# A change to a kernel

A Trainium2 kernel in Tile for eight cores. Each change is traced through the code before it is run; then its result is given, and at the end why.

## The inputs

From the reference program:

~~~python
kernel_name = 'mk_seq_preln_d1_jaxref_r8_d3fe8d'
~~~

The reference program's inputs, by name, type and shape, before any split over the cores:

~~~text
L0_attn_x: bfloat16 [2, 2048, 128]
L0_attn_Wq: bfloat16 [128, 128]
L0_attn_bq: bfloat16 [128]
L0_attn_Wk: bfloat16 [128, 128]
L0_attn_bk: bfloat16 [128]
L0_attn_Wv: bfloat16 [128, 1024]
L0_attn_bv: bfloat16 [1024]
L0_attn_gamma: bfloat16 [128]
L0_attn_beta: bfloat16 [128]
L0_ffn_Wg: bfloat16 [128, 8]
L0_ffn_bg: bfloat16 [8]
L0_ffn_W0: bfloat16 [8, 128, 512]
L0_ffn_b0: bfloat16 [8, 512]
L0_ffn_W1: bfloat16 [8, 128, 512]
L0_ffn_b1: bfloat16 [8, 512]
L0_ffn_W2: bfloat16 [8, 512, 128]
L0_ffn_b2: bfloat16 [8, 128]
~~~

## The kernel

This version passes the check below.

~~~python
import numpy as np
import concourse.bass as bass
import concourse.tile as tile
from concourse import mybir
from concourse.masks import make_identity
F32 = mybir.dt.float32
BF16 = mybir.dt.bfloat16
F16 = mybir.dt.float16
U32 = mybir.dt.uint32
AF = mybir.ActivationFunctionType
OP = mybir.AluOpType
AX = mybir.AxisListType
EPS = 1e-5
SHIFT = 7.0
def input_shard_spec():
    hp = ("core_b", "hbm")
    return {
        "L0_attn_x": ("core_a", None, None),
        "L0_attn_Wq": (None, hp),
        "L0_attn_bq": (hp,),
        "L0_attn_Wk": (None, hp),
        "L0_attn_bk": (hp,),
        "L0_attn_Wv": (None, hp),
        "L0_attn_bv": (hp,),
    }
def kernel(tc, ins, outs):
    nc = tc.nc
    x = ins["L0_attn_x"]
    out = outs[0]
    pe, dve, act, pool, sp = nc.tensor, nc.vector, nc.scalar, nc.gpsimd, nc.sync
    import contextlib
    with contextlib.ExitStack() as st:
        cst = st.enter_context(tc.sbuf_pool(name="cst", bufs=1))
        wrk = st.enter_context(tc.sbuf_pool(name="wrk", bufs=2))
        ppool = st.enter_context(tc.sbuf_pool(name="pp", bufs=6))
        psS = st.enter_context(tc.psum_pool(name="psS", bufs=2))
        psP = st.enter_context(tc.psum_pool(name="psP", bufs=1))
        xt = cst.tile([128, 16, 128], BF16, name="xt")
        xsrc = x[0].rearrange("(p n) d -> p n d", n=16)
        wk = cst.tile([128, 32], BF16, name="wk")
        wq = cst.tile([128, 32], BF16, name="wq")
        wv = cst.tile([128, 256], BF16, name="wv")
        gba = cst.tile([128, 1], BF16, name="gba")
        gbb = cst.tile([128, 1], BF16, name="gbb")
        bqr = cst.tile([1, 32], BF16, name="bqr")
        bvr = cst.tile([1, 256], BF16, name="bvr")
        xr = cst.tile([128, 2, 2, 128], BF16, name="xr")
        sp.dma_start(out=xt[:, 0:4, :], in_=xsrc[:, 0:4, :])
        sp.dma_start(out=gba[:], in_=ins["L0_attn_gamma"][:].rearrange("(p o) -> p o", o=1))
        sp.dma_start(out=wk[:], in_=ins["L0_attn_Wk"][:, :])
        sp.dma_start(out=wq[:], in_=ins["L0_attn_Wq"][:, :])
        sp.dma_start(out=xt[:, 4:8, :], in_=xsrc[:, 4:8, :])
        sp.dma_start(out=gbb[:], in_=ins["L0_attn_beta"][:].rearrange("(p o) -> p o", o=1))
        sp.dma_start(out=bqr[:], in_=ins["L0_attn_bq"][:].rearrange("(o c) -> o c", o=1))
        sp.dma_start(out=wv[:], in_=ins["L0_attn_Wv"][:, :])
        sp.dma_start(out=xt[:, 8:12, :], in_=xsrc[:, 8:12, :])
        sp.dma_start(out=xt[:, 12:16, :], in_=xsrc[:, 12:16, :])
        sp.dma_start(out=bvr[:], in_=ins["L0_attn_bv"][:].rearrange("(o c) -> o c", o=1))
        pid = sp.partition_id()
        xrows = x[0][bass.ds((pid % 4) * 512, 512), :]
        w1s = cst.tile([128, 8, 512], BF16, name="w1s")
        w0s = cst.tile([128, 8, 512], BF16, name="w0s")
        w2s = cst.tile([128, 8, 4, 128], BF16, name="w2s")
        w1b = cst.tile([128, 8, 512], BF16, name="w1b")
        w0b = cst.tile([128, 8, 512], BF16, name="w0b")
        W0, W1, W2 = ins["L0_ffn_W0"], ins["L0_ffn_W1"], ins["L0_ffn_W2"]
        wg = cst.tile([128, 8], BF16, name="wg")
        wgb = cst.tile([128, 8], BF16, name="wgb")
        b2 = cst.tile([8, 128], BF16, name="b2")
        for k in range(2):
            es = slice(4 * k, 4 * k + 4)
            for ws, wb, W in ((w1s, w1b, W1), (w0s, w0b, W0)):
                sp.dma_start(out=ws[0:127, es], in_=W[es, 0:127, :].rearrange("e d h -> d e h"))
                sp.dma_start(out=wb[0:127, es], in_=W[es, 127:128, :].rearrange("e o h -> o e h").broadcast_to([127, 4, 512]))
            if k == 0:
                sp.dma_start(out=w1s[127:128, :, :], in_=ins["L0_ffn_b1"][:, :].unsqueeze(0))
                sp.dma_start(out=w0s[127:128, :, :], in_=ins["L0_ffn_b0"][:, :].unsqueeze(0))
                sp.dma_start(out=xr[:], in_=xrows.rearrange("(h p u) d -> p h u d", h=2, u=2))
                sp.dma_start(out=wg[0:127], in_=ins["L0_ffn_Wg"][0:127, :])
                dve.memset(wgb[:], 0.0)
                sp.dma_start(out=wgb[0:127], in_=ins["L0_ffn_Wg"][127:128, :].broadcast_to([127, 8]))
                sp.dma_start(out=wg[127:128], in_=ins["L0_ffn_bg"][:].unsqueeze(0))
                sp.dma_start(out=b2[:], in_=ins["L0_ffn_b2"][:, :])
        for k in range(2):
            es = slice(4 * k, 4 * k + 4)
            sp.dma_start(out=w2s[:, es], in_=W2[es, :, :].rearrange("e (j p) d -> p e j d", p=128))
        scr = cst.tile([128, 1], F32, name="scr")
        zz = cst.tile([128, 512], BF16, name="zz")
        idb = cst.tile([128, 128], BF16, name="idb")
        idf = cst.tile([128, 128], F32, name="idf")
        amat = cst.tile([128, 128], F32, name="amat")
        gw = cst.tile([128, 128], F32, name="gw")
        wvf = cst.tile([128, 32], F32, name="wvf")
        gv = cst.tile([128, 32], F32, name="gv")
        bvs = cst.tile([1, 32], F32, name="bvs")
        ones1 = cst.tile([1, 128], F32, name="ones1")
        oneb = cst.tile([1, 1], BF16, name="oneb")
        mhalf = cst.tile([128, 8], F32, name="mhalf")
        ebase = cst.tile([128, 1], F32, name="ebase")
        mone = cst.tile([128, 1], F32, name="mone")
        vall = cst.tile([128, 16, 2, 17], F16, name="vall")
        iota = cst.tile([128, 8], F32, name="iota")
        kT = cst.tile([128, 2048], BF16, name="kT")
        qT = [cst.tile([128, 2048], BF16, name=f"qT{h}") for h in range(2)]
        xff = [cst.tile([128, 128], F32, name=f"xff{u}") for u in range(4)]
        ET = mybir.EngineType
        st.enter_context(tc.manual_schedule(engines={ET.PE, ET.Activation, ET.DVE, ET.Pool}))
        dve.memset(idb[:], 0.0)
        pool.affine_select(out=idb[:], in_=idb[:], compare_op=OP.not_equal, fill=1.0, base=0, pattern=[[-1, 128]], channel_multiplier=1)
        dve.memset(scr[:], 1.0)
        act.activation(scr[:], scr[:], AF.Exp)
        dve.memset(zz[:], 0.0)
        def warm(n, tag):
            wm = psP.tile([128, 512], F32, name="wm", tag=tag)
            for _ in range(n):
                pe.matmul(wm[:], zz[:, 0:128], zz[:], start=True, stop=True)
        warm(2, "y")
        warm(2, "h")
        dve.memset(gw[:, 32:96], 0.0)
        dve.tensor_copy(idf[:], idb[:])
        dve.tensor_scalar(amat[:], idf[:], 1.0 / 128.0, None, OP.subtract)
        KPAD = float(np.array([0x3F803F80], dtype=np.uint32).view(np.float32)[0])
        assert -4.0 * SHIFT / 32.0 == -0.875
        QPAD = float(np.array([0xBF60BF60], dtype=np.uint32).view(np.float32)[0])
        def pad(t, c0, c1, v):
            pool.memset(t[96:128, c0 * 512 : c1 * 512].bitcast(F32), v)
        pad(kT, 0, 1, KPAD)
        pad(qT[0], 0, 1, QPAD)
        pool.memset(oneb[:], 1.0)
        pool.memset(mhalf[:], -0.5)
        pool.memset(vall[:], 1.0)
        pool.memset(mone[:], -1.0)
        pool.memset(ones1[:], 1.0)
        pool.memset(ebase[:], 2.718281828459045)
        pad(qT[0], 1, 2, QPAD)
        pad(kT, 1, 4, KPAD)
        for e in range(8):
            pool.memset(iota[:, e : e + 1], float(e))
        for u in range(4):
            pool.memset(xff[u][:, 127:128], 1.0)
        gbf = cst.tile([128, 2], F32, name="gbf")
        wh = cst.tile([128, 3, 96], BF16, name="wh")
        wvh = cst.tile([128, 32], BF16, name="wvh")
        wvl = cst.tile([128, 32], BF16, name="wvl")
        wr3 = cst.tile([128, 2, 96], BF16, name="wr3")
        bq3 = cst.tile([1, 2, 96], BF16, name="bq3")
        wl = cst.tile([128, 3, 96], BF16, name="wl")
        qb = cst.tile([128, 2], F32, name="qb")
        bvb = cst.tile([128, 32], F32, name="bvb")
        xrb = cst.tile([128, 2, 2, 128], F32, name="xrb")
        xT = cst.tile([128, 2048], BF16, name="xT")
        Rb = cst.tile([96, 2048], F32, name="Rb")
        stt_ = cst.tile([128, 16, 6], F32, name="bnst")
        mv = cst.tile([128, 16, 2], F32, name="mv")
        vv = cst.tile([128, 16], F32, name="vv")
        rr = cst.tile([128, 16], F32, name="rr")
        wps = {}
        def prep_w1():
            dve.tensor_copy(gbf[:, 0:1], gba[:])
            dve.tensor_scalar(gw[:, 0:32], wk[:], gbf[:, 0:1], None, OP.mult)
            dve.tensor_scalar(gw[:, 32:128].rearrange("p (h c) -> p h c", c=48)[:, :, 0:16], wq[:].rearrange("p (h c) -> p h c", h=2), gbf[:, 0:1], None, OP.mult)
            wps["k"] = psP.tile([128, 128], F32, name="wps", tag="pv")
            pe.matmul(wps["k"][:, 0:96], amat[:], gw[:, 0:96], start=True, stop=True)
            rep = wps["k"][:, 0:96].rearrange("p (a c) -> p a c", a=3).unsqueeze(2).broadcast_to([128, 3, 3, 32])
            act.copy(wh[:].rearrange("p a (r c) -> p a r c", r=3), rep)
        def prep_w2():
            rep = wps["k"][:, 0:96].rearrange("p (a c) -> p a c", a=3).unsqueeze(2).broadcast_to([128, 3, 3, 32])
            dve.tensor_tensor(wl[:].rearrange("p a (r c) -> p a r c", r=3), rep, wh[:].rearrange("p a (r c) -> p a r c", r=3), OP.subtract)
        def prep_qb():
            pool.memset(wr3[:], 0.0)
            pool.memset(bq3[:], 0.0)
            for h in range(2):
                hs = slice(h * 16, h * 16 + 16)
                pool.tensor_copy(wr3[:, h].rearrange("p (r c) -> p r c", r=3)[:, :, hs], wq[:, hs].unsqueeze(1).broadcast_to([128, 3, 16]))
                pool.tensor_copy(bq3[:, h].rearrange("p (r c) -> p r c", r=3)[:, :, hs], bqr[:, hs].unsqueeze(1).broadcast_to([1, 3, 16]))
        def qb_mm():
            t = psP.tile([128, 2], F32, name="qbp", tag="pv")
            wps["q"] = t
            for h in range(2):
                pe.matmul(t[0:96, h : h + 1], wr3[:, h, :], gbb[:],
                          start=(h == 0), stop=False, skip_group_check=True)
                pe.matmul(t[0:96, h : h + 1], bq3[:, h, :], oneb[:],
                          start=False, stop=(h == 1), skip_group_check=True)
        def prep_qb2():
            dve.tensor_copy(qb[0:96, :], wps["q"][0:96, :])
        def prep_v():
            dve.tensor_copy(gbf[:, 1:2], gbb[:])
            dve.tensor_reduce(wvf[:], wv[:].rearrange("p (c k) -> p c k", k=8), AX.X, OP.add)
            dve.tensor_scalar(gv[:], wvf[:], gbf[:, 0:1], None, OP.mult)
            t = psP.tile([128, 32], F32, name="wvp", tag="pv")
            wps["v"] = t
            pe.matmul(t[:], amat[:], gv[:], start=True, stop=True)
        def prep_v2():
            t = wps["v"]
            dve.tensor_copy(wvh[:], t[:])
            dve.tensor_tensor(wvl[:], t[:], wvh[:], OP.subtract)
        def prep_bv():
            dve.tensor_reduce(bvs[:], bvr[:].rearrange("p (c k) -> p c k", k=8), AX.X, OP.add)
        def prep_bv2():
            t = psP.tile([128, 32], F32, name="bvp", tag="y")
            wps["b"] = t
            pe.matmul(t[:], gbf[:, 1:2].broadcast_to([128, 128]), wvf[:], start=True, stop=False)
            pe.matmul(t[:], ones1[:], bvs[:], start=False, stop=True)
        def prep_bv3():
            dve.tensor_copy(bvb[:], wps["b"][:])
            for h in range(2):
                dve.tensor_tensor(
                    xrb[:, h].rearrange("p u (a b) -> p (u a) b", b=16), xr[:, h].rearrange("p u (a b) -> p (u a) b", b=16),
                    bvb[:, h * 16 : h * 16 + 16].unsqueeze(1).broadcast_to([128, 16, 16]), OP.add)
        def stats(c, now=True):
            ns = range(4 * c, 4 * c + 4)
            cs = slice(4 * c, 4 * c + 4)
            for n in ns:
                dve.bn_stats(stt_[:, n, :], xt[:, n, :])
            for n in ns:
                dve.bn_aggr(mv[:, n, :], stt_[:, n, :])
            dve.tensor_scalar(vv[:, cs], mv[:, cs, 1], 1.0 + EPS, EPS * EPS, OP.mult, OP.add)
            if now:
                rpow(c)
        def rpow(c):
            cs = slice(4 * c, 4 * c + 4)
            pool.tensor_tensor(rr[:, cs], vv[:, cs], mhalf[:, 0:4], OP.pow)
        PT = {}
        def trans(c, eng, tag):
            th = psP.tile([128, 512], BF16, name="th", tag=tag)
            for k in range(4):
                pe.transpose(th[:, k * 128 : k * 128 + 128], xt[:, 4 * c + k, :], idb[:])
            eng(xT[:, c * 512 : c * 512 + 512], th[:])
        def rbc_mm(c, tag="h"):
            rp = psP.tile([128, 512], F32, name="rp", tag=tag)
            PT[("r", c)] = rp
            for k in range(4):
                n = 4 * c + k
                pe.transpose(rp[0:96, k * 128 : k * 128 + 128], rr[:, n : n + 1].broadcast_to([128, 96]), idf[:])
        def rbc_ev(c, eng):
            eng(Rb[:, c * 512 : c * 512 + 512], PT.pop(("r", c))[0:96, :])
        def rbc(c, eng):
            rbc_mm(c)
            rbc_ev(c, eng)
        def proj_mm(j, c, ps):
            sl = slice(c * 512, c * 512 + 512)
            pe.matmul(ps[0:96, :], wh[:, j, :], xT[:, sl], start=True, stop=False)
            pe.matmul(ps[0:96, :], wl[:, j, :], xT[:, sl], start=False, stop=True)
        def proj_tmp(c, ps):
            tmp = wrk.tile([96, 512], F32, name="ptmp", tag="ptmp", bufs=3)
            dve.tensor_tensor(tmp[:], ps[0:96, :], Rb[:, c * 512 : c * 512 + 512], OP.mult)
            return tmp
        def proj_hi(j, c, tmp, eng):
            sl = slice(c * 512, c * 512 + 512)
            if j == 0:
                (act.copy if eng is act else eng.tensor_copy)(kT[0:96, sl], tmp[:])
            elif eng is act:
                act.activation(qT[j - 1][0:96, sl], tmp[:], AF.Identity, bias=qb[0:96, j - 1 : j])
            else:
                eng.tensor_scalar(qT[j - 1][0:96, sl], tmp[:], qb[0:96, j - 1 : j], None, OP.add)
        def proj_lo(j, c, tmp, eng):
            sl = slice(c * 512, c * 512 + 512)
            if j == 0:
                eng.tensor_tensor(kT[64:96, sl], tmp[64:96, :], kT[64:96, sl], OP.subtract)
            else:
                dst = qT[j - 1][32:64, sl]
                eng.scalar_tensor_tensor(dst, tmp[32:64, :], qb[32:64, j - 1 : j], dst, OP.add, OP.subtract)
        def proj_a(j, c, tag):
            ps = psP.tile([128, 512], F32, name="pj", tag=tag)
            proj_mm(j, c, ps)
            PT[(j, c)] = proj_tmp(c, ps)
        def proj_b(j, c, hi, lo):
            tmp = PT.pop((j, c))
            proj_hi(j, c, tmp, hi)
            proj_lo(j, c, tmp, lo)
        def proj_all(j, c, tag, hi, lo):
            ps = psP.tile([128, 512], F32, name="pj", tag=tag)
            proj_mm(j, c, ps)
            tmp = proj_tmp(c, ps)
            proj_hi(j, c, tmp, hi)
            proj_lo(j, c, tmp, lo)
        def vproj(c, tag):
            vp = psP.tile([128, 8, 32], F32, name="vp", tag=tag)
            PT[("v", c)] = vp
            for k in range(8):
                n = 8 * c + k
                tsl = slice(n * 128, n * 128 + 128)
                pe.matmul(vp[:, k, :], xT[:, tsl], wvh[:], start=(k == 0), stop=False, skip_group_check=True)
                pe.matmul(vp[:, k, :], xT[:, tsl], wvl[:], start=False, stop=(k == 7), skip_group_check=True)
        def vproj_b(c):
            cs = slice(8 * c, 8 * c + 8)
            vp = PT.pop(("v", c))
            dve.tensor_tensor(vall[:, cs, :, 0:16], vp[:].rearrange("p k (h c) -> p k h c", h=2),
                              rr[:, cs].unsqueeze(2).unsqueeze(3).broadcast_to([128, 8, 2, 16]), OP.mult)
        wgf = cst.tile([128, 8], F32, name="wgf")
        b2f = cst.tile([8, 128], BF16, name="b2f")
        def prep_expert(e):
            for ws, wb in ((w1s, w1b), (w0s, w0b)):
                pool.tensor_tensor(ws[0:127, e, :], ws[0:127, e, :], wb[0:127, e, :], OP.subtract)
        def prep_gate():
            pool.tensor_tensor(wgf[:], wg[:], wgb[:], OP.subtract)
            pool.tensor_scalar(b2f[:], b2[:], 2.0, None, OP.mult)
        P_ = {}
        S_ = {}
        PV = {}
        ST = {}
        def qk(un, st, keep=0):
            hl, u = un // 2, un % 2
            s = psS.tile([128, 1024], F32, name="S", tag="S")
            if keep:
                pe.matmul(s[:, 0:keep], kT[:, 0:128], qT[0][:, 0:keep], start=True, stop=True)
            for k, (i, c) in enumerate(st):
                o = u * 1024 + c * 512
                pe.matmul(s[:, k * 512 : k * 512 + 512], kT[:, i * 128 : i * 128 + 128], qT[hl][:, o : o + 512], start=True, stop=True)
            S_[(un, tuple(st))] = s
        def ex(un, st):
            s = S_.pop((un, tuple(st)))
            p = ppool.tile([128, 1024], F16, name="p", tag="p")
            act.activation(p[:], s[:], AF.Exp, scale=0.25)
            P_[(un, tuple(st))] = p
        def pvs(un, st, stop=False):
            hl = un // 2
            first = un not in PV
            if first:
                PV[un] = psP.tile([128, 8, 17], F32, name="pvt", tag="pv")
            pv = PV[un]
            p = P_.pop((un, tuple(st)))
            for k, (i, c) in enumerate(st):
                for m in range(4):
                    pe.matmul(pv[:, c * 4 + m, :], p[:, k * 512 + m * 128 : k * 512 + m * 128 + 128], vall[:, i, hl, :],
                              start=(first and k == 0 and m == 0), stop=stop, skip_group_check=True)
        def pre_a(un):
            hl, u = un // 2, un % 2
            pv = PV.pop(un)
            rec = wrk.tile([128, 8], F32, name="rec")
            dve.reciprocal(rec[:], pv[:, :, 16])
            x1 = wrk.tile([128, 128], F32, name="x1")
            x1v = x1[:].rearrange("p (a b) -> p a b", a=8)
            dve.tensor_tensor(x1v, pv[:, :, 0:16], rec[:].unsqueeze(2).broadcast_to([128, 8, 16]), OP.mult)
            ST[un] = dict(x1=x1)
        def pre_a2(un):
            hl, u = un // 2, un % 2
            x1 = ST[un]["x1"]
            (pool if un in (1, 2) else dve).tensor_tensor(x1[:], x1[:], xrb[:, hl, u, :], OP.add)
        def pre_a3(un):
            x1 = ST[un]["x1"]
            bs = wrk.tile([128, 6], F32, name="bs")
            m2 = wrk.tile([128, 2], F32, name="m2")
            dve.bn_stats(bs[:], x1[:])
            dve.bn_aggr(m2[:], bs[:])
            ve = wrk.tile([128, 1], F32, name="ve")
            (pool if un in (1, 2) else dve).tensor_scalar(ve[:], m2[:, 1:2], EPS, None, OP.add)
            rs = wrk.tile([128, 1], F32, name="rs")
            pool.tensor_tensor(rs[:], ve[:], mhalf[:, 0:1], OP.pow)
            ST[un].update(m2=m2, rs=rs)
        def pre_b(un):
            d = ST[un]
            xn = xff[un]
            (pool if un in (1, 2) else dve).tensor_scalar(xn[:, 0:127], d["x1"][:, 0:127], d["m2"][:, 0:1], d["rs"][:], OP.subtract, OP.mult)
        def pre_c(un, tag="y"):
            d = ST[un]
            xn = xff[un]
            tp = psP.tile([128, 128], F32, name="tp", tag=tag)
            pe.transpose(tp[:], xn[:], idf[:])
            xTb = wrk.tile([128, 128], BF16, name="xTb")
            xTf = wrk.tile([128, 128], F32, name="xTf")
            dve.tensor_copy(xTb[:], tp[:])
            dve.tensor_copy(xTf[:], tp[:])
            d["xTb"], d["xTf"] = xTb, xTf
        def gate_a(un, tag="y"):
            d = ST[un]
            lg = psP.tile([128, 8], F32, name="lg", tag=tag)
            pe.matmul(lg[:], d["xTf"][:], wgf[:], start=True, stop=True)
            lgs = wrk.tile([128, 8], F32, name="lgs")
            dve.tensor_copy(lgs[:], lg[:])
            m8 = wrk.tile([128, 8], F32, name="m8")
            i8 = wrk.tile([128, 8], U32, name="i8")
            dve.max(m8[:], lgs[:])
            dve.max_index(i8[:], m8[:], lgs[:])
            d["m8"], d["i8"] = m8, i8
        def gate_b(un):
            d = ST[un]
            m8, i8 = d["m8"], d["i8"]
            df = wrk.tile([128, 1], F32, name="df")
            pool.tensor_tensor(df[:], m8[:, 1:2], m8[:, 0:1], OP.subtract)
            e_ = wrk.tile([128, 1], F32, name="ex")
            pool.tensor_tensor(e_[:], ebase[:], df[:], OP.pow)
            idx = wrk.tile([128, 2], F32, name="idx")
            pool.tensor_copy(idx[:], i8[:, 0:2])
            sm = wrk.tile([128, 1], F32, name="sm")
            pool.tensor_scalar(sm[:], e_[:], 1.0, 2.0 if un < 3 else 1.0, OP.add, OP.mult)
            w1 = wrk.tile([128, 1], F32, name="w1")
            pool.tensor_tensor(w1[:], sm[:], mone[:], OP.pow)
            w2 = wrk.tile([128, 1], F32, name="w2")
            pool.tensor_tensor(w2[:], w1[:], e_[:], OP.mult)
            c1 = wrk.tile([128, 8], F32, name="c1")
            cc = wrk.tile([128, 8], F32, name="cc")
            pool.tensor_scalar(c1[:], iota[:], idx[:, 0:1], w1[:], OP.is_equal, OP.mult)
            pool.tensor_scalar(cc[:], iota[:], idx[:, 1:2], w2[:], OP.is_equal, OP.mult)
            pool.tensor_tensor(cc[:], cc[:], c1[:], OP.add)
            ccb = wrk.tile([128, 8], BF16, name="ccb")
            pool.tensor_copy(ccb[:], cc[:])
            d["cc"], d["ccb"] = cc, ccb
        def gate_c(un, tag="y"):
            d = ST[un]
            ct = psP.tile([8, 128], BF16, name="ct", tag=tag)
            pe.transpose(ct[:], d["ccb"][:], idb[:])
            cts = wrk.tile([8, 128], BF16, name="cts")
            dve.tensor_copy(cts[:], ct[:])
            d["cts"] = cts
        def gate_d(un, tag="y"):
            d = ST[un]
            bp = psP.tile([128, 128], F32, name="bp", tag=tag)
            pe.matmul(bp[:], d["cts"][:], (b2f if un < 3 else b2)[:], start=True, stop=True)
            dve.tensor_tensor(d["x1"][:], d["x1"][:], bp[:], OP.add)
        def ffn_upg(un, e, big=False):
            d = ST[un]
            if big:
                gh = psS.tile([128, 1024], F32, name="S", tag="S")
                g, h = gh[:, 0:512], gh[:, 512:1024]
            else:
                g = psP.tile([128, 512], F32, name="g", tag="g")[:]
                h = psP.tile([128, 512], F32, name="h", tag="h")[:]
            d[("gh", e)] = (g, h)
            for j in range(4):
                pe.matmul(g[:, j * 128 : j * 128 + 128], w1s[:, e, j * 128 : j * 128 + 128], d["xTb"][:], start=(j == 0), stop=(j == 3), skip_group_check=True)
        def ffn_uph(un, e):
            d = ST[un]
            h = d[("gh", e)][1]
            for j in range(4):
                pe.matmul(h[:, j * 128 : j * 128 + 128], w0s[:, e, j * 128 : j * 128 + 128], d["xTb"][:], start=(j == 0), stop=(j == 3), skip_group_check=True)
        def ffn_nl(un, e):
            d = ST[un]
            g, h = d.pop(("gh", e))
            if un == 3:
                sl = wrk.tile([128, 512], BF16, name="sl")
                act.activation(sl[:], g, AF.Silu)
                if e % 2 == 1:
                    hc = wrk.tile([128, 512], BF16, name="hc")
                    act.copy(hc[:], h)
                    h = hc[:]
                d[("s", e)] = (sl, h)
            else:
                t = wrk.tile([128, 512], F32, name="t")
                act.activation(t[:], g, AF.Tanh, scale=0.5)
                s = wrk.tile([128, 512], F32, name="s")
                dve.scalar_tensor_tensor(s[:], t[:], 1.0, g, OP.add, OP.mult)
                d[("s", e)] = (s, h)
        def ffn_nl2(un, e):
            d = ST[un]
            s, h = d.pop(("s", e))
            uu = wrk.tile([128, 512], BF16, name="uu")
            dve.tensor_tensor(uu[:], s[:], h, OP.mult)
            d[("u", e)] = uu
        def ffn_down(un, e, tag="y"):
            d = ST[un]
            uu = d.pop(("u", e))
            y = psP.tile([128, 128], F32, name="yt", tag=tag)
            for j in range(4):
                pe.matmul(y[:], uu[:, j * 128 : j * 128 + 128], w2s[:, e, j, :], start=(j == 0), stop=(j == 3))
            d[("y", e)] = y
        def ffn_acc(un, e):
            d = ST[un]
            y = d.pop(("y", e))
            acc = d["x1"]
            if e == 7:
                acc = cst.tile([128, 128], BF16, name=f"res{un}")
                d["res"] = acc
            dve.scalar_tensor_tensor(acc[:], y[:], d["cc"][:, e : e + 1], d["x1"][:], OP.mult, OP.add)
        outr = out[:, :, :].rearrange("b s d -> (b s) d").rearrange("(r h p u) d -> h u p r d", r=8, h=2, u=2)
        def send(un):
            hl, u = un // 2, un % 2
            res = ST[un]["res"]
            ev = cst.tile([128, 8, 128], BF16, name=f"ev{un}")
            with tc.collective(replica_groups=[list(range(8))], shared_outs=[ev[:]], sems=1) as cc:
                (recv,) = cc.sems
                cc.remote_dma_broadcast_einops(ev[:], res[:], remote_sem=recv, repeat="R p f -> S p R f")
                cc.wait_inc(recv, 16, acquire=[ev[:]])
            sp.dma_start(out=outr[hl, u], in_=ev[:])
        acp, dcp = act.copy, dve.tensor_copy
        A = [[(0, 0), (1, 0)], [(2, 0), (3, 0)], [(0, 1), (1, 1)], [(2, 1), (3, 1)]]
        F = [[(i, 0), (i, 1)] for i in range(16)]
        trans(0, acp, "g")
        stats(0)
        warm(3, "h")
        prep_w1()
        trans(1, acp, "y")
        prep_qb()
        rbc(0, acp)
        stats(1)
        prep_w2()
        k0 = psS.tile([128, 1024], F32, name="S", tag="S")
        q0 = psS.tile([128, 1024], F32, name="S", tag="S")
        proj_mm(0, 0, k0[:, 0:512])
        proj_mm(1, 0, q0[:, 0:512])
        qb_mm()
        rbc_mm(1)
        warm(4, "y")
        tk = proj_tmp(0, k0[:, 0:512])
        tq = proj_tmp(0, q0[:, 0:512])
        proj_hi(0, 0, tk, act)
        prep_qb2()
        stats(2, False)
        proj_hi(1, 0, tq, act)
        proj_lo(0, 0, tk, pool)
        rpow(2)
        rbc_ev(1, acp)
        trans(2, acp, "g")
        trans(3, acp, "pv")
        proj_lo(1, 0, tq, dve)
        p1 = psP.tile([128, 512], F32, name="pj", tag="y")
        p2 = psP.tile([128, 512], F32, name="pj", tag="h")
        proj_mm(1, 1, p1)
        proj_mm(0, 1, p2)
        qk(0, A[0])
        ex(0, A[0])
        qk(0, A[1])
        rbc_mm(2, "g")
        tq = proj_tmp(1, p1)
        tk = proj_tmp(1, p2)
        p1 = psP.tile([128, 512], F32, name="pj", tag="y")
        proj_mm(0, 2, p1)
        rbc_ev(2, acp)
        ex(0, A[1])
        proj_hi(1, 1, tq, dve)
        proj_lo(1, 1, tq, dve)
        proj_hi(0, 1, tk, dve)
        proj_lo(0, 1, tk, pool)
        p2 = psP.tile([128, 512], F32, name="pj", tag="h")
        proj_mm(0, 3, p2)
        qk(0, A[2])
        ex(0, A[2])
        prep_v()
        tk = proj_tmp(2, p1)
        qk(0, A[3])
        ex(0, A[3])
        prep_v2()
        proj_hi(0, 2, tk, dve)
        proj_lo(0, 2, tk, pool)
        p1 = psP.tile([128, 512], F32, name="pj", tag="y")
        proj_mm(1, 2, p1)
        vproj(0, "pv")
        vproj_b(0)
        prep_bv()
        stats(3)
        qk(0, F[4])
        ex(0, F[4])
        tq = proj_tmp(2, p1)
        proj_hi(1, 2, tq, dve)
        proj_lo(1, 2, tq, dve)
        pvs(0, A[0])
        pvs(0, A[1])
        qk(0, F[5])
        ex(0, F[5])
        pvs(0, A[2])
        pvs(0, A[3])
        qk(0, F[6])
        ex(0, F[6])
        rbc_mm(3, "g")
        rbc_ev(3, acp)
        vproj(1, "y")
        tk = proj_tmp(3, p2)
        proj_hi(0, 3, tk, dve)
        proj_lo(0, 3, tk, pool)
        vproj_b(1)
        pad(qT[0], 2, 4, QPAD)
        prep_gate()
        pvs(0, F[4])
        qk(0, F[7])
        ex(0, F[7])
        pvs(0, F[5])
        qk(0, F[8])
        ex(0, F[8])
        pvs(0, F[6])
        qk(0, F[9])
        seq = [(un, F[i]) for un in range(4) for i in range(16)]
        ev = {}
        def at(g, f, *a):
            ev.setdefault(g, []).append((f, a))
        at(9, proj_a, 1, 3, "h")
        at(10, proj_b, 1, 3, dve, dve)
        for c in range(4):
            g = (10, 12, 14, 15)[c]
            at(g, proj_a, 2, c, "gyhg"[c])
            at(g + 1, proj_b, 2, c, dve, dve)
        at(13, prep_bv2)
        at(13, prep_bv3)
        for e in range(5):
            at(9 + e, prep_expert, e)
        at(11, pad, qT[1], 0, 4, QPAD)
        at(17, prep_expert, 5)
        at(18, prep_expert, 6)
        at(21, prep_expert, 7)
        for un in range(3):
            o = 16 * (un + 1)
            at(o, pre_a, un)
            at(o, pre_a2, un)
            at(o, pre_a3, un)
            at(o, pre_b, un)
            at(o + 3, pre_c, un)
            at(o + 4, gate_a, un)
            at(o + 4, gate_b, un)
            at(o + 10, gate_c, un)
            at(o + 12, gate_d, un)
            for e in range(8):
                at(o + 4 + 2 * e, ffn_upg, un, e)
                at(o + 4 + 2 * e, ffn_uph, un, e)
                at(o + 4 + 2 * e, ffn_nl, un, e)
                at(o + 4 + 2 * e, ffn_nl2, un, e)
                g = o + 7 + 2 * e
                at(g, ffn_down, un, e)
                at(g, ffn_acc, un, e)
            at(o + 23, send, un)
        order = (gate_c, gate_d, ffn_uph, pre_c, pre_a2, ffn_nl, pre_a3, pre_b, gate_a, gate_b, ffn_nl2, ffn_down, ffn_acc)
        for g in range(9, 64):
            evs = ev.get(g, [])
            def run(*fs):
                for f, a in evs:
                    if f in fs:
                        f(*a)
            ex(*seq[g])
            run(ffn_upg)
            if g == 9:
                pvs(*seq[7])
            pvs(*seq[g - 1], stop=(g % 16 == 0))
            run(pre_a)
            if g + 1 < 64:
                qk(*seq[g + 1], keep=256 if g < 20 else 0)
            for f in order:
                run(f)
            for f, a in evs:
                if f not in order and f not in (ffn_upg, pre_a):
                    f(*a)
        rest = [x for g in range(64, 80) for x in ev.get(g, [])]
        def rem(f, e):
            for f_, a in rest:
                if f_ is f and a[1] == e:
                    f(*a) if f is not ffn_upg else f(*a, True)
        def wsm(n):
            wm = psP.tile([128, 512], F32, name="wms", tag="pv")
            for _ in range(n):
                pe.matmul(wm[:], zz[:, 0:128], zz[:], start=True, stop=True)
        rem(ffn_upg, 6)
        rem(ffn_uph, 6)
        pvs(*seq[63], stop=True)
        pre_a(3)
        rem(ffn_nl, 6)
        pre_a2(3)
        pre_a3(3)
        rem(ffn_upg, 7)
        rem(ffn_uph, 7)
        rem(ffn_nl, 7)
        rem(ffn_down, 5)
        rem(ffn_acc, 5)
        pre_b(3)
        wsm(3)
        pre_c(3, "h")
        rem(ffn_nl2, 6)
        gate_a(3, "g")
        ffn_upg(3, 0, True)
        ffn_uph(3, 0)
        rem(ffn_down, 6)
        ffn_nl(3, 0)
        rem(ffn_nl2, 7)
        rem(ffn_acc, 6)
        gate_b(3)
        ffn_nl2(3, 0)
        rem(ffn_down, 7)
        ffn_upg(3, 1, True)
        ffn_uph(3, 1)
        rem(ffn_acc, 7)
        send(2)
        ffn_nl(3, 1)
        yt = ("y", "g", "h")
        for e in range(8):
            if e + 1 < 8:
                ffn_nl2(3, e + 1)
            ffn_down(3, e, yt[e % 3])
            if e + 2 < 8:
                ffn_upg(3, e + 2, True)
                ffn_uph(3, e + 2)
                ffn_nl(3, e + 2)
            ffn_acc(3, e)
            if e == 3:
                gate_c(3, "pv")
            if e == 4:
                gate_d(3, "pv")
        send(3)
~~~

## The check

Each version is built for the chip and then run in the instruction-level simulator with its race detector on. The run must end, and the outputs must be finite and agree with the reference within bounds. A version can fail by a data race, a semaphore race, a deadlock, NaN or inf, wrong values, a read of memory that it has not written, or a refusal by the build. The simulator fills memory that was never written with NaN and refuses most reads of bytes that still belong to an earlier tile. Tile gives a tile its slot at its first write; tiles of one tag take their slots in the order in which the code first writes them, while other ready work may be reordered; a deadlock over slots is found when the kernel is built.

## Change 1, to the kernel above

~~~diff
--- before.py
+++ after.py
@@ -100,6 +100,11 @@
         mone = cst.tile([128, 1], F32, name="mone")
         vall = cst.tile([128, 16, 2, 17], F16, name="vall")
         iota = cst.tile([128, 8], F32, name="iota")
+        okt = [cst.tile([128, 8], BF16, name=f"okt{k}") for k in range(2)]
+        gd1 = cst.tile([128, 8], BF16, name="gd1")
+        gd2 = cst.tile([128, 8], BF16, name="gd2")
+        onec = cst.tile([128, 1], BF16, name="onec")
+        idh = cst.tile([128, 128], F16, name="idh")
         kT = cst.tile([128, 2048], BF16, name="kT")
         qT = [cst.tile([128, 2048], BF16, name=f"qT{h}") for h in range(2)]
         xff = [cst.tile([128, 128], F32, name=f"xff{u}") for u in range(4)]
@@ -138,6 +143,10 @@
             pool.memset(iota[:, e : e + 1], float(e))
         for u in range(4):
             pool.memset(xff[u][:, 127:128], 1.0)
+        for u in range(2):
+            pool.memset(okt[u][:], 1.0)
+        pool.memset(onec[:], 1.0)
+        pool.tensor_copy(idh[:], idb[:])
         gbf = cst.tile([128, 2], F32, name="gbf")
         wh = cst.tile([128, 3, 96], BF16, name="wh")
         wvh = cst.tile([128, 32], BF16, name="wvh")
@@ -332,7 +341,71 @@
             x1 = wrk.tile([128, 128], F32, name="x1")
             x1v = x1[:].rearrange("p (a b) -> p a b", a=8)
             dve.tensor_tensor(x1v, pv[:, :, 0:16], rec[:].unsqueeze(2).broadcast_to([128, 8, 16]), OP.mult)
-            ST[un] = dict(x1=x1)
+            ST[un] = dict(x1=x1, rec=rec)
+        def check(un):
+            rec = ST[un]["rec"]
+            pool.tensor_scalar(gd1[:], rec[:], 1.6e-5, None, OP.is_gt)
+            pool.tensor_scalar(gd2[:], rec[:], 16.0, None, OP.is_lt)
+            pool.tensor_tensor(gd1[:], gd1[:], gd2[:], OP.mult)
+            pool.tensor_tensor(okt[un // 3][:], okt[un // 3][:], gd1[:], OP.mult)
+        def verdict(k, tag):
+            v = psP.tile([1, 8], F32, name="vd", tag=tag)
+            pe.matmul(v[:], onec[:], okt[k][:], start=True, stop=True)
+            f = cst.tile([1, 1], F32, name=f"vf{k}")
+            dve.tensor_reduce(f[:], v[:], AX.X, OP.add)
+            fi = cst.tile([1, 1], mybir.dt.int32, name=f"vi{k}")
+            dve.tensor_scalar(fi[:], f[:], 1023.5, None, OP.is_lt)
+            return nc.values_load(fi[0:1, 0:1], min_val=0, max_val=1)
+        def slow_att(un):
+            hl, u = un // 2, un % 2
+            pv = psP.tile([128, 8, 17], F32, name="pvt", tag="pv")
+            PV[un] = pv
+            for m in range(8):
+                qs = qT[hl][:, u * 1024 + m * 128 : u * 1024 + m * 128 + 128]
+                S2 = []
+                mx = wrk.tile([128, 2], F32, name="mx")
+                for half in range(2):
+                    sp_ = psS.tile([128, 1024], F32, name="S", tag="S")
+                    for k in range(2):
+                        pe.matmul(sp_[:, k * 512 : k * 512 + 512], qs, kT[:, half * 1024 + k * 512 : half * 1024 + k * 512 + 512], start=True, stop=True)
+                    dve.tensor_reduce(mx[:, half : half + 1], sp_[:], AX.X, OP.max)
+                    S2.append(sp_)
+                nm = wrk.tile([128, 1], F32, name="nm")
+                dve.tensor_tensor(nm[:], mx[:, 0:1], mx[:, 1:2], OP.max)
+                dve.tensor_scalar(nm[:], nm[:], -0.25, None, OP.mult)
+                for half in range(2):
+                    p = ppool.tile([128, 1024], F16, name="p", tag="p")
+                    act.activation(p[:], S2[half][:], AF.Exp, scale=0.25, bias=nm[:])
+                    for k in range(2):
+                        pt = psP.tile([128, 512], F16, name="pt", tag="gh"[k])
+                        for j in range(4):
+                            pe.transpose(pt[:, j * 128 : j * 128 + 128], p[:, k * 512 + j * 128 : k * 512 + j * 128 + 128], idh[:])
+                        ps = wrk.tile([128, 512], F16, name="ps")
+                        dve.tensor_copy(ps[:], pt[:])
+                        for j in range(4):
+                            i = half * 8 + k * 4 + j
+                            pe.matmul(pv[:, m, :], ps[:, j * 128 : j * 128 + 128], vall[:, i, hl, :],
+                                      start=(m == 0 and i == 0), stop=(m == 7 and i == 15), skip_group_check=True)
+        def slow(un):
+            keep = ST[un]["res"]
+            slow_att(un)
+            pre_a(un)
+            pre_a2(un)
+            pre_a3(un)
+            pre_b(un)
+            pre_c(un)
+            gate_a(un)
+            gate_b(un)
+            gate_c(un)
+            gate_d(un)
+            ST[un]["res"] = keep
+            for e in range(8):
+                ffn_upg(un, e)
+                ffn_uph(un, e)
+                ffn_nl(un, e)
+                ffn_nl2(un, e)
+                ffn_down(un, e)
+                ffn_acc(un, e)
         def pre_a2(un):
             hl, u = un // 2, un % 2
             x1 = ST[un]["x1"]
@@ -459,8 +532,9 @@
             y = d.pop(("y", e))
             acc = d["x1"]
             if e == 7:
-                acc = cst.tile([128, 128], BF16, name=f"res{un}")
-                d["res"] = acc
+                if "res" not in d:
+                    d["res"] = cst.tile([128, 128], BF16, name=f"res{un}")
+                acc = d["res"]
             dve.scalar_tensor_tensor(acc[:], y[:], d["cc"][:, e : e + 1], d["x1"][:], OP.mult, OP.add)
         outr = out[:, :, :].rearrange("b s d -> (b s) d").rearrange("(r h p u) d -> h u p r d", r=8, h=2, u=2)
         def send(un):
@@ -605,7 +679,7 @@
                 g = o + 7 + 2 * e
                 at(g, ffn_down, un, e)
                 at(g, ffn_acc, un, e)
-            at(o + 23, send, un)
+            at(o + 2, check, un)
         order = (gate_c, gate_d, ffn_uph, pre_c, pre_a2, ffn_nl, pre_a3, pre_b, gate_a, gate_b, ffn_nl2, ffn_down, ffn_acc)
         for g in range(9, 64):
             evs = ev.get(g, [])
@@ -664,7 +738,13 @@
         ffn_upg(3, 1, True)
         ffn_uph(3, 1)
         rem(ffn_acc, 7)
-        send(2)
+        fA = verdict(0, "pv")
+        with tc.If(fA != 0, preferred_fallthrough_block=False):
+            for un in range(3):
+                slow(un)
+        for un in range(3):
+            send(un)
+        check(3)
         ffn_nl(3, 1)
         yt = ("y", "g", "h")
         for e in range(8):
@@ -680,4 +760,8 @@
                 gate_c(3, "pv")
             if e == 4:
                 gate_d(3, "pv")
+            if e == 5:
+                fB = verdict(1, "pv")
+        with tc.If(fB != 0, preferred_fallthrough_block=False):
+            slow(3)
         send(3)
~~~

### Trace

1. Hunks in order.
 - Hunk 1: new `cst` tiles `okt[0..1]`, `gd1`, `gd2` [128,8] BF16, `onec` [128,1] BF16, `idh` [128,128] F16.
 - Hunk 2: Pool sets `okt` and `onec` to 1.0 and copies `idb` into `idh`.
 - Hunk 3: `pre_a` also keeps `rec`. New functions: `check` (Pool on `rec`, `okt`), `verdict` (PSUM tag given by the caller, `vf{k}`, `vi{k}`, `values_load`), `slow_att` (PSUM tags "pv", "S", "g", "h"; `pp` tag "p"; `wrk` tiles `mx`, `nm`, `ps`), and `slow` (the whole unit again).
 - Hunk 4: `ffn_acc` reuses `d["res"]` if it is present.
 - Hunk 5: `send` at `o + 23` becomes `check` at `o + 2`.
 - Hunk 6: before `ffn_nl(3, 1)` come `verdict(0, "pv")`, an `If` holding `slow(0..2)`, three `send` calls and `check(3)`.
 - Hunk 7: `verdict(1, "pv")` at e == 5, and an `If` holding `slow(3)` before `send(3)`.

2. Hunks 1 and 2. Who writes the new tiles before their first read? `okt` and `onec` are written by `pool.memset`, and `gd1` and `gd2` by the first two lines of `check`. `idh` is copied from `idb`, which `dve.memset` and `pool.affine_select` fill earlier. All are SBUF, so Pool may touch them. The growth is a few hundred bytes per partition. Closed.

3. `check`. `rec` is a `wrk` tile with two slots, written by `dve.reciprocal(rec[:], pv[:, :, 16])`. For un = 0, `pre_a` runs at g = 16 and `check` at g = 18. The next `rec` is at g = 32, in the other slot. The comparisons yield 0 or 1, exact in BF16. `okt[un // 3]` is `okt[0]` for un 0, 1, 2 and `okt[1]` for un 3. Closed.

4. `verdict`. The matmul has K = 128, M = 1, N = 8, with BF16 operands and an F32 output in tag "pv". The sum of 8 columns of 128 ones is 1024, so `is_lt 1023.5` gives 0 and the branch is skipped on good data. Is "pv" free at `verdict(0, "pv")`? Its last earlier users are the unit-3 `pvt`, read by `pre_a(3)`, and the `wms` tile of `wsm(3)`, whose matmuls are already written. It is free. A 0 verdict does not remove the branch body from the build, however; its tiles still need slots.

5. `slow_att`, operands. Scores are taken with `qs` stationary [128,128] and `kT` moving in 512 columns, so each matmul fills one bank. The F16 transpose writes an F16 `pt` through the F16 `idh`, with 128 contiguous columns; an even unit-step run that starts on a 4-byte boundary, as each does here, lands in place by the Trainium skill's PSUM page. `pv[:, m, :]` starts only at m = 0, i = 0, and later columns find clear bits and overwrite, which is the one-`first_mm` idiom. The operands are legal.

6. `slow_att`, slots of tag "S". `psS` has `bufs=2`, and each tile is 1024 F32 = 4096 B = 2 banks. Four banks go to "S" and four to the `psP` tags "y", "h", "pv", "g", so all 8 banks are in use and no third "S" slot exists. For m = 0, half 0 writes one tile and half 1 another, both appended to `S2`. The first reader that can finish with them is `act.activation(p[:], S2[half][:], AF.Exp, scale=0.25, bias=nm[:])`. Its bias `nm` needs `mx[:, 1:2]`, which is reduced from half 1. Half 0 therefore cannot be released before half 1 has been written, and both slots are needed at once.

7. Which "S" tiles are alive on entry to the first `If`? The lines before it are `ffn_upg(3, 0, True)`, `ffn_uph(3, 0)`, `ffn_nl(3, 0)`, `ffn_nl2(3, 0)`, `ffn_upg(3, 1, True)`, `ffn_uph(3, 1)`. With `big=True` each call takes `psS.tile(..., tag="S")`.
 - Expert 0: g is read by Silu in `ffn_nl(3, 0)`. Since 0 % 2 == 0, h stays in PSUM and `ffn_nl2(3, 0)` reads it. Both come before the `If`, so its slot frees.
 - Expert 1: eight matmuls write g and h before the `If`. Its readers are `act.activation(sl[:], g, AF.Silu)` and `act.copy(hc[:], h)` in `ffn_nl(3, 1)`. The diff shows that call after the `If`, after the three `send` calls and after `check(3)`.

 One "S" slot is therefore held across the whole `If`.

8. Can the branch still get two slots? In `slow(0)`, m = 0, half 0 takes the slot of expert 0. Half 1 must wait for expert 1's tile, whose last reader is `act.copy(hc[:], h)` behind the `If`. Could that reader move ahead? ACT is listed in `tc.manual_schedule(engines={ET.PE, ET.Activation, ET.DVE, ET.Pool})`, and an `If` is scheduled as one unit, so outside instructions are not interleaved with its contents. Could half 1 reuse half 0's slot instead? By step 6, half 0 still awaits its Exp, which awaits half 1. The cycle is: half-1 matmul, slot of (3,1), `ffn_nl(3, 1)`, end of `If`, half-1 matmul. It holds whichever slot half 0 receives, and the data do not matter, because slots are assigned when the kernel is built.

9. Did the earlier code avoid this? There, only `send(2)` stood between `ffn_uph(3, 1)` and `ffn_nl(3, 1)`, and `send` takes no "S" tile. The ring of two was enough. The new conditional is the first user of "S" between that write and its reads.

10. Remaining places. `x1`, `rec`, `xTb`, `cc` and `ccb` of unit 3 also live across the first `If`, each holding one of two `wrk` slots. `slow` takes one of each per unit, and the three units follow one another, so the freed slot can serve each in turn; no certain fault there. "g", "h" and "y" hold no tile pending across the `If`: `rem(ffn_acc, 7)` precedes it, and `gate_a(3, "g")` has been read. `uu` of (3, 0) is pending in one of two slots, and `slow` needs one at a time.

11. The second `If` stands after the e loop. Every unit-3 "S" tile has been read by then: (3, 7) by `ffn_nl2(3, 7)` at e == 6. `slow(3)` has both slots, so no cycle there. In `slow`, `ST[un]["res"] = keep` is set before the loop, and `ffn_acc` at e == 7 writes the same `res` that `send` reads. Closed.

12. Weighing. The arithmetic of the guard and the operands hold up. The handling of `tc.If` under manual scheduling is not printed, so a refusal of another kind cannot be excluded, but nothing printed points to one. The certain fault is the "S" ring: two slots needed inside the branch while one is pinned by a tile read only after it. The forecast is a slot deadlock found at build.

Verdict before the run: it deadlocks (chance of passing: 4 in 100).

### Result

The version deadlocked.

~~~text
concourse.bass_interp.DeadlockException: Deadlock detected!
Tile S_2164 (needed by I-2161, BassTileConditionalBlock from kernel.py::742) is waiting for a slot of tag 'S' (without tag= or offset=, a tile's tag is its name) of pool 'psS' (bufs=2); only 1 of that tag's slots is held (by S_2130), but this control-flow block can't start until as many are free as its body uses.
If the tiles on a line above must be live at the same time, raise bufs= for their tag or give some of them another tag.
Core 0, ins I-4297, InstRemoteDMABroadcastHostgenTriggerAnt from kernel.py::544 deadlocked waiting for instruction I-2161, BassTileConditionalBlock from kernel.py::742 to start in instruction I-4297
Core 0, ins I-4298, InstRegisterAlu from kernel.py::544 deadlocked waiting for instruction I-4297, InstRemoteDMABroadcastHostgenTriggerAnt from kernel.py::544 to start in instruction I-4298
Core 0, ins I-4299, InstRemoteDMABroadcastHostgenTriggerAnt from kernel.py::546 deadlocked waiting for instruction I-4297, InstRemoteDMABroadcastHostgenTriggerAnt from kernel.py::544 to complete in instruction I-4299
Core 0, ins I-4299, InstRemoteDMABroadcastHostgenTriggerAnt from kernel.py::546 deadlocked waiting for instruction I-2872, InstTensorScalarPtr from kernel.py::538 to complete in instruction I-4299
Core 0, ins I-4299, InstRemoteDMABroadcastHostgenTriggerAnt from kernel.py::546 deadlocked waiting for instruction I-4298, InstRegisterAlu from kernel.py::544 to start in instruction I-4299
Core 0, ins I-4300, InstRemoteWaitInc from kernel.py::547 deadlocked waiting for instruction I-4299, InstRemoteDMABroadcastHostgenTriggerAnt from kernel.py::546 to complete in instruction I-4300
Core 0, ins I-4300, InstRemoteWaitInc from kernel.py::547 deadlocked waiting for instruction I-4297, InstRemoteDMABroadcastHostgenTriggerAnt from kernel.py::544 to start in instruction I-4300
[cut]
~~~

## Trying a fix

Steps 7 and 8 found it: S_2130 is the tile of `ffn_upg(3, 1, True)`, S_2164 is wanted by the conditional I-2161. A body using both slots must start with none held; placed after the expert loop, it also meets no unit-3 `x1`, `rec`, `xTb`, `cc`, `ccb` or `uu`.

~~~diff
--- before.py
+++ after.py
@@ -739,10 +739,4 @@
         ffn_uph(3, 1)
         rem(ffn_acc, 7)
-        fA = verdict(0, "pv")
-        with tc.If(fA != 0, preferred_fallthrough_block=False):
-            for un in range(3):
-                slow(un)
-        for un in range(3):
-            send(un)
         check(3)
         ffn_nl(3, 1)
@@ -763,4 +757,10 @@
             if e == 5:
                 fB = verdict(1, "pv")
+        fA = verdict(0, "pv")
+        with tc.If(fA != 0, preferred_fallthrough_block=False):
+            for un in range(3):
+                slow(un)
+        for un in range(3):
+            send(un)
         with tc.If(fB != 0, preferred_fallthrough_block=False):
             slow(3)
~~~

After the loop every unit-3 tile of tags `S`, `g`, `h`, `y` and `pv` has been read, so both `S` slots are free for the body, and the `wrk` tags are free too. `check(3)` still precedes `verdict(1, "pv")`. Space is unchanged. The value `fB` now lives across the first conditional, and the build never got past that block, so a second fault inside `slow` or at a `send` may still show. Chance of passing: 66 in 100.

The patched version passed the check.

The run confirms that the conditional builds once it stands after the expert loop; the patched version was not run on a chip. The patch cures the fault. It puts the three sends, units 0 to 2, behind the unit-3 expert loop. By step 4 good data skip both bodies, so the pass does not show that their values are right. The run does not show whether the `wrk` tiles held at the old place would have blocked too, since both kinds moved away together.

## Why change 1 failed

The deciding rule comes from the message: for a tag whose tiles its body first writes itself, like "S" here, a control-flow block starts only when as many slots are free as its body uses. The body of the first `If` uses both "S" slots, so one tile written before it and read only after it is enough to stop it. Before the change, only `rem(ffn_acc, 7)` and `send(2)` stood in that gap, and neither takes an "S" tile.

On a chip. The build stops while the instructions are being ordered, so no program exists and nothing reaches a chip.

The trace in hindsight. The forecast was right. Steps 6 to 8 decided it. Step 10 is left open: it counts one slot at a time, while the block must find free at its start as many slots as its body uses. `x1`, `rec`, `xTb`, `cc` and `ccb` of unit 3 and `uu` of (3, 0) each hold one of two `wrk` slots there, and whether the rule asks for both is not shown, because the patched version moved the block past their last reads. Step 9's "only `send(2)`" overlooks `rem(ffn_acc, 7)`. Step 11 misnames a reader: the tile of (3, 7) is last read by `act.copy(hc[:], h)` in `ffn_nl(3, 7)` at e == 5, and `ffn_nl2(3, 7)` reads `hc`; its conclusion stands, and the patched version relies on it for both conditionals. Step 8's "whichever slot half 0 receives" describes an entry the block never makes; it waits whole. Step 8 leaned on the unprinted scheduling of `tc.If`; the message settles that the block waits for its slots before it starts.

To carry over. When a control-flow block is inserted into a manually ordered stretch, count for each tag the slots its body uses, and check that as many remain free beside the tiles written before the block but read only after it.
